# A change to a kernel

A Trainium2 kernel in raw Bass. Each change is traced through the code before it is run; then its result is given, and at the end why.

## The inputs

From the reference program:

~~~python
kernel_name = 'mk_macaron_d1_jaxref_r8_326379'
_drawn_inputs = setup_inputs
def setup_inputs(seed: int=0):
    np.random.seed(seed)
    _w = jnp.asarray
    def _L0_attn_setup():
        import jax, jax.numpy as jnp
        import numpy as np
        H = 16
        G = 4
        MAX_POS = 128
        key = jax.random.key(seed)
        ks = jax.random.split(key, 6)
        B, T, D = (8, 128, 128)
        hd = D // H
        s = 0.02
        return {'x': jax.random.normal(ks[0], (B, T, D), jnp.float32), 'Wq': jax.random.normal(ks[1], (D, D), jnp.float32) * s, 'Wk': jax.random.normal(ks[2], (hd * G, D), jnp.float32) * s, 'Wv': jax.random.normal(ks[3], (hd * G, D), jnp.float32) * s, 'Wo': jax.random.normal(ks[4], (D, D), jnp.float32) * s, 'E': jax.random.normal(ks[5], (2 * MAX_POS - 1, hd), jnp.float32) * s}
    _L0_attn_in = _L0_attn_setup()
    def _L0_ffn_setup():
        import jax, jax.numpy as jnp
        import numpy as np
        D_MODEL = 128
        M = 64
        INNER = 16
        key = jax.random.key(seed)
        ks = jax.random.split(key, 9)
        def init(k, shape, fan_in):
            bound = 1.0 / np.sqrt(fan_in)
            return jax.random.uniform(k, shape, jnp.float32, -bound, bound)
        x = jax.random.normal(ks[0], (16, 512, D_MODEL), dtype=jnp.float32)
        Win = init(ks[1], (D_MODEL, M), D_MODEL)
        bin_ = init(ks[2], (M,), D_MODEL)
        W1 = init(ks[3], (M, INNER), 1)
        b1 = init(ks[4], (M, INNER), 1)
        W2 = init(ks[5], (M, INNER), INNER)
        b2 = init(ks[6], (M,), INNER)
        Wout = init(ks[7], (M, D_MODEL), M)
        bout = init(ks[8], (D_MODEL,), M)
        return {'x': x, 'Win': Win, 'bin_': bin_, 'W1': W1, 'b1': b1, 'W2': W2, 'b2': b2, 'Wout': Wout, 'bout': bout}
    _L0_ffn_in = _L0_ffn_setup()
    _d = {'L0_attn_x': _L0_attn_in['x'], 'L0_attn_Wq': _L0_attn_in['Wq'], 'L0_attn_Wk': _L0_attn_in['Wk'], 'L0_attn_Wv': _L0_attn_in['Wv'], 'L0_attn_Wo': _L0_attn_in['Wo'], 'L0_attn_E': _L0_attn_in['E'], 'L0_ffn_Win': _L0_ffn_in['Win'], 'L0_ffn_bin_': _L0_ffn_in['bin_'], 'L0_ffn_W1': _L0_ffn_in['W1'], 'L0_ffn_b1': _L0_ffn_in['b1'], 'L0_ffn_W2': _L0_ffn_in['W2'], 'L0_ffn_b2': _L0_ffn_in['b2'], 'L0_ffn_Wout': _L0_ffn_in['Wout'], 'L0_ffn_bout': _L0_ffn_in['bout']}
    _x0 = _d['L0_attn_x']
    _d['L0_attn_x'] = jax.random.normal(jax.random.fold_in(jax.random.key(seed), 1), (2, 1024, 128), dtype=_x0.dtype)
    del _x0
    return _d
def setup_inputs(seed=0):
    import zlib
    import numpy as np
    out = dict(_drawn_inputs(seed))
    spreads = {}
    factors = {'L0_attn_Wq': 8.0,
     'L0_attn_Wk': 8.0,
     'L0_attn_Wv': 8.0,
     'L0_attn_Wo': 8.0,
     'L0_attn_E': 8.0,
     'L0_ffn_bin_': 8.0}
    for name, (base, spread) in spreads.items():
        noise = np.random.default_rng([zlib.crc32(name.encode()), seed]).standard_normal(out[name].shape)
        drawn = base * np.exp(spread * noise) if base else spread * noise
        out[name] = jnp.asarray(drawn.astype(out[name].dtype))
    for name, factor in factors.items():
        out[name] = (out[name] * factor).astype(out[name].dtype)
    return out
~~~

## The kernel

This version passes the check below. Parts that the changes do not touch are left out, as marked.

~~~python
from contextlib import ExitStack
import concourse.bass as bass
from concourse import mybir
F32 = mybir.dt.float32
BF16 = mybir.dt.bfloat16
ALU = mybir.AluOpType
ACT = mybir.ActivationFunctionType
AX_X = mybir.AxisListType.X
P = 128
B, T, D = 2, 1024, 128
H, G, HD = 16, 4, 8
REACH = 127
NE = 2 * REACH + 1
M, INNER = 64, 16
EPS = 1e-5
NT = B * T // P
QT = T // P
UNITS = B * H // 2
SETS = 4
BANK = 512
WIN = 3 * P
QEW = 256
SLOT = P + T * QEW + P
Q_PART = (0, 0, 0, 1, 1, 2)
K_PART = (0, 1, 2, 0, 1, 0)
KS = HD * len(Q_PART)
KM = KS + 3
QD = 3 * HD + 3
HB = 64
PE_UNITS, ACT_UNITS = 10, 4
OWN_UNITS = INNER - PE_UNITS - ACT_UNITS
ACT_ORDER = (0, 10, 1, 2, 11, 3, 4, 12, 5, 6, 13, 7, 8, 9)
assert sorted(ACT_ORDER) == list(range(PE_UNITS + ACT_UNITS))
ACT_FIRST = 11
PE_FIRST = sum(j < PE_UNITS for j in ACT_ORDER[:ACT_FIRST])
DVE_UNITS = OWN_UNITS + ACT_UNITS
DVE_ORDER = (14, 10, 11, 15, 12, 13)
S_LEAD = 12
M_LEAD = S_LEAD - 8
Q_LEAD = 20
Q_FIRST = 2 * QT
SLOTS = UNITS * QT
BODY = SETS * QT
LOOP_FROM = QT
LOOPS = (SLOTS - Q_LEAD - LOOP_FROM) // BODY
LOOP_TO = LOOP_FROM + LOOPS * BODY
def wait(eng, sem, value):
    if isinstance(value, int) and value <= 0:
        return
    eng.wait_ge(sem, value)
def hold(eng, passed):
    eng.sem_inc(passed, 1)
def over_slots(eng, slot):
    for n in range(-Q_LEAD, LOOP_FROM):
        slot((0, n), n)
    with eng.Fori(0, LOOPS) as turn:
        for j in range(LOOP_FROM, LOOP_FROM + BODY):
            slot((turn, j), None)
    for n in range(LOOP_TO, SLOTS + 2):
        slot((0, n), n)
def ahead(at, lead):
    return at[0], at[1] + lead
def slot_no(at, times=1, plus=0):
    return at[0] * (BODY * times) + (at[1] * times + plus)
def unit_no(at, times=1, plus=0):
    return at[0] * (SETS * times) + (at[1] // QT * times + plus)
def key_tile(at):
    return at[1] % QT
def set_of(at):
    return at[1] // QT % SETS
def loads_of(at, loads):
    return at[0] * (16 * loads) + 16 * loads * (at[1] // BODY + 1)
def within(static, lead, count=SLOTS):
    return static is None or 0 <= static + lead < count
def macaron_attention(nc, x, w_rows, w_channels, E_t, e_masks, k_shift, b_out, out):
    with ExitStack() as ctx:
        def sb(name, shape, dt):
            return ctx.enter_context(nc.sbuf_tensor(name, shape, dt))
        def sem(name):
            return ctx.enter_context(nc.semaphore(name))
        q_parts = nc.dram_tensor("q_parts", [2 * UNITS, QD, T], BF16, kind="Internal").ap()
        k_parts = nc.dram_tensor("k_parts", [B, 2 * G, 3 * HD, T], BF16, kind="Internal").ap()
        qe_dram = nc.dram_tensor("qe_dram", [SETS * 2, SLOT], F32, kind="Internal").ap()
        ps = ctx.enter_context(nc.psum_tensor("ps", [P, 8, BANK], F32))
        MISC, OUT_BANK, T_BANK, S_BANK = 0, 1, 2, 4
        ident = sb("ident", [P, P], F32)
        x1 = sb("x1", [P, NT, D], F32)
        attn = sb("attn", [P, QT, B * D], F32)
# ... lines 89 to 91 left out
        win, wq, wk = w_row[:, 0:M], w_row[:, at_q:at_k], w_row[:, at_k:at_v]
        wv, wo = w_row[:, at_v:at_o], w_row[:, at_o:at_o + D]
        w_chan = sb("w_chan", [P, 3 * INNER + 2 + D], F32)
        bin_c, w1_c, b1_c = w_chan[:, 0:1], w_chan[:, 1:1 + INNER], w_chan[:, 1 + INNER:1 + 2 * INNER]
        w2_c = w_chan[:, 1 + 2 * INNER:1 + 3 * INNER]
        b2_c, wout = w_chan[:, 1 + 3 * INNER:2 + 3 * INNER], w_chan[:, 2 + 3 * INNER:]
# ... lines 98 to 103 left out
        bias = sb("bias", [P, SETS, 2, QT, WIN], F32)
# ... lines 105 to 119 left out
        used = [0]
        def part(cols, dt=F32):
            words = cols if dt == F32 else cols // 2
            v = room[:, used[0]:used[0] + words]
            used[0] += words
            return v if dt == F32 else v.bitcast(dt)
        def tiles(cols=QT * D):
            return part(cols).rearrange("p (t d) -> p t d", d=D)
        w2_diag = part(PE_UNITS * P).rearrange("p (j n) -> p j n", j=PE_UNITS)
        x_in, xn, xn_t, x_biased = [tiles()], [tiles()], [part(T)], [tiles()]
        hidden = part(4 * BANK).rearrange("p (j t) -> p j t", j=4)
        s_t = part(T).rearrange("p (b t) -> p b t", b=B)
        hidden_dve = part(ACT_UNITS * BANK).rearrange("p (j t) -> p j t", j=ACT_UNITS)
        hidden_own, h_pre = part(BANK), part(BANK)
        g_sum = part(T).rearrange("p (b t) -> p b t", b=B)
        g_t = part(T).rearrange("p (b t) -> p b t", b=B)
        stats = part(NT * 6).rearrange("p (t s) -> p t s", t=NT)
        mean_var = part(NT * 2).rearrange("p (t s) -> p t s", t=NT)
        var_eps = part(NT)
        rstd = part(NT)
        e_rev = part(QEW)
        q_split, k_split = [], []
        for b in range(B):
            if b == 1:
# ... lines 144 to 177 left out
        xnt_by_act = sem("xnt_by_act")
        xnt_by_dve = sem("xnt_by_dve")
        x_biased_ready = sem("x_biased_ready")
        s_in_psum = sem("s_in_psum")
        s_by_act = sem("s_by_act")
# ... lines 183 to 186 left out
        g_step = sem("g_step")
# ... lines 188 to 208 left out
        qe_staged = sem("qe_staged")
# ... lines 210 to 215 left out
        near_done = sem("near_done")
        far_done = sem("far_done")
        row_max_ready = sem("row_max_ready")
        max_in_psum = sem("max_in_psum")
        max_step = sem("max_step")
        max_rows_placed = sem("max_rows_placed")
# ... lines 222 to 227 left out
        attn_ready = sem("attn_ready")
        at_in_psum = sem("at_in_psum")
        at_by_act = sem("at_by_act")
        at_by_dve = sem("at_by_dve")
        proj_in_psum = sem("proj_in_psum")
        x2_ready = sem("x2_ready")
# ... lines 234 to 238 left out
        Q_LOADS, KV_LOADS = 6, 7
        def bank(b, i):
            return 4 * b + i
        def flat(v):
            return v.rearrange("p t d -> p (t d)")
        block = ctx.enter_context(nc.Block())
        def near_tiles(qt):
            return [kt for kt in (qt - 1, qt, qt + 1) if 0 <= kt < QT]
        def bank_of_qe(n):
            return OUT_BANK if n is not None and n < Q_FIRST and n % 2 else MISC
        @block.sync
        def _(sp):
            for c in range(2):
                sp.dma_start(x_in[c], x_dram[:, 8 * c:8 * c + 8, :]).then_inc(x_loaded[c], 16)
            sp.wait_ge(consts_ready, 2)
            sp.dma_start(qe_dram[:, 0:P], zeros[:]).then_inc(pads_written, 16)
# ... lines 255 to 259 left out
            def store_q(b):
                if b == 0:
                    sp.wait_ge(q_split_step, 5)
                else:
                    sp.wait_ge(q_cut_by_act, 3)
                for i in range(3):
                    dst = q_parts[b * H:(b + 1) * H, HD * i:HD * i + HD, :]
                    sp.dma_start(dst, q_split[b][:, i, :]).then_inc(q_stored, 16)
            def store_k(b):
                if b == 0:
                    sp.wait_ge(k_split_step, 5)
                else:
                    sp.wait_ge(k_cut_by_act, 3)
                for i in range(3):
                    dst = k_parts[b, :, HD * i:HD * i + HD, :]
                    sp.dma_start(dst, k_split[b][:, i, :]).then_inc(k_stored, 16)
            def load_q(u, s):
                wait(sp, pv_done, QT * (u - SETS) + QT)
                hold(sp, sp_passed)
                for h in range(2):
                    for i, r in enumerate((0, 3, 5)):
                        times = Q_PART.count(i)
                        end = QD if i == 2 else HD * i + HD
                        src = one(q_parts.rearrange("(u h) r t -> u h r t", h=2)[:, h, HD * i:end, :], u)
                        rows = HB * h + HD * r
                        if times > 1:
                            src = src.rearrange("(o d) t -> o d t", o=1).broadcast_to([times, HD, T])
                        sp.dma_start(q_set[rows:rows + times * (end - HD * i), s, h, :], src).then_inc(q_loaded[s], 16)
            def load_kv(uk, s):
                for h in range(2):
                    for r, n in ((0, 3), (3, 2), (5, 1)):
                        b, g = (uk // G, uk % G)
                        if isinstance(uk, int):
                            src = k_parts[b].rearrange("(v g) r t -> g r v t", g=G)[g, 0:HD * n]
                        else:
                            src = k_parts[bass.ds(b, 1)].rearrange("o (v g) r t -> (o g) r v t", g=G)
                            src = src[bass.ds(g, 1), 0:HD * n].rearrange("o r v t -> (o r) v t")
                        rows = HB * h + HD * r
                        sp.dma_start(k_set[rows:rows + HD * n, s, :, :], src).then_inc(kv_loaded[s], 16)
                v_by_unit = v_all[:].rearrange("p b g k c -> p (b g) (k c)")
                src = v_by_unit[:, uk, :] if isinstance(uk, int) else v_by_unit[:, bass.ds(uk, 1), :]
                dst = v_set[:, s, :, :].rearrange("p k c -> p (k c)")
                if not isinstance(uk, int):
                    dst = v_set[:, s:s + 1, :, :].rearrange("p s k c -> p s (k c)")
                sp.dma_start(dst, src).then_inc(kv_loaded[s], 16)
# ... lines 305 to 311 left out
            def store_qe(u, s, h):
                sp.wait_ge(qe_staged, 8 * u + 4 * h + 4)
                hold(sp, sp_passed)
                wait(sp, bias_loaded[h], 16 * u)
                hold(sp, sp_passed)
                z = 2 * s + h
                dst = qe_dram[z, P:P + T * QEW].rearrange("(t p w) -> p t w", p=P, w=QEW)
                sp.dma_start(dst, qe_stage[:, h, :, :]).then_inc(qe_stored[h], 16)
            def load_skewed(u, s, h):
                sp.wait_ge(qe_stored[h], 16 * u + 16)
                hold(sp, sp_passed)
                wait(sp, st_ready, 4 * QT * (u - SETS + 1))
                hold(sp, sp_passed)
                z = 2 * s + h
                src = bass.AP(qe_dram.tensor, z * SLOT + P - 1, [[QEW - 1, P], [P * QEW, QT], [1, WIN]])
                sp.dma_start(bias[:, s, h, :, :], src).then_inc(bias_loaded[h], 16)
            def max_rows(u, s):
                sp.wait_ge(max_step, 5 * u + 5)
                hold(sp, sp_passed)
                for h in range(2):
                    for i in range(3):
                        row = HB * h + KS + i
                        sp.dma_start(q_set[row:row + 1, s, h, :],
                                     neg_part[QT * h:QT * h + QT, i, :]).then_inc(max_rows_placed, 16)
            def step(i, j, static, uk):
                if within(static, 3, UNITS):
                    load_q(i + 3, (j + 3) % SETS)
                    load_kv(uk, (j + 3) % SETS)
                if within(static, 2, UNITS):
                    store_qe(i + 2, (j + 2) % SETS, 1)
                    load_skewed(i + 2, (j + 2) % SETS, 1)
                if within(static, 1, UNITS):
                    max_rows(i + 1, (j + 1) % SETS)
                if within(static, 3, UNITS):
                    store_qe(i + 3, (j + 3) % SETS, 0)
                    load_skewed(i + 3, (j + 3) % SETS, 0)
# ... lines 348 to 362 left out
            for h in range(2):
                store_qe(1, 1, h)
                load_skewed(1, 1, h)
            store_q(1)
            store_k(1)
            sp.wait_ge(q_stored, 96)
            sp.wait_ge(k_stored, 96)
            sp.wait_ge(v_ready, NT)
            load_q(2, 2)
            load_kv(1, 2)
            max_rows(0, 0)
            store_qe(2, 2, 0)
            load_skewed(2, 2, 0)
            step(0, 0, 0, 1)
            with sp.Fori(0, LOOPS) as turn:
# ... lines 378 to 381 left out
            for c in range(4):
                sp.wait_ge(x_new, 4 + c + 1)
                sp.dma_start(out_dram[:, 4 * c:4 * c + 4, :], xn[c // 2][:, 4 * (c % 2):4 * (c % 2) + 4, :]).then_inc(out_stored, 16)
            sp.wait_ge(out_stored, 64)
        @block.gpsimd
        def _(pool):
            pool.memset(ident[:], 0.0).then_inc(ident_zero, 1)
            pool.wait_ge(ident_zero, 1)
            pool.affine_select(out=ident[:], in_=ident[:], compare_op=ALU.not_equal, fill=1.0, base=0,
# ... lines 391 to 394 left out
            def rstd_of(r):
                for c in range(2):
                    cols = slice(QT * (r % B) + 4 * c, QT * (r % B) + 4 * c + 4)
                    pool.wait_ge(var_ready, 2 * r + c + 1)
                    pool.tensor_tensor(rstd[:, cols], var_eps[:, cols], minus_half[:, cols], ALU.pow
                                       ).then_inc(rstd_ready, 1)
            def diagonals():
                for j in range(PE_UNITS):
                    pool.tensor_scalar(w2_diag[:, j, :], ident[:], w2_c[:, j:j + 1], None, ALU.mult).then_inc(diag_ready, 1)
            def x_biased_of(b, src):
                bout_all = bout[:].rearrange("p (o d) -> p o d", o=1).broadcast_to([P, QT, D])
                pool.tensor_tensor(x_biased[b], src, bout_all, ALU.add).then_inc(x_biased_ready, 1)
# ... lines 407 to 451 left out
            def step(i, j, static):
                if within(static, 2, UNITS):
                    keep_last(i + 2, 1)
                    fix(i + 2, (j + 2) % SETS, 1)
                if static == -2:
                    rests_of_parts()
                if within(static, 3, UNITS):
                    keep_last(i + 3, 0)
                    fix(i + 3, (j + 3) % SETS, 0)
# ... lines 461 to 465 left out
            for i in range(1 + LOOPS * SETS, UNITS):
                step(i, i % SETS, i)
            pool.wait_ge(st_ready, 4 * QT * (UNITS - SETS + 1))
            diagonals()
            for b in range(B):
                rstd_of(4 + b)
            for b in range(B):
                x_biased_of(b, x1[:, QT * b:QT * b + QT, :])
        @block.scalar
        def _(act):
            def xn_t_copy(r):
                b = r % B
                act.wait_ge(xnt_in_psum, 2 * r + 1)
                act.copy(xn_t[b][:, 0:BANK], ps[:, bank(b, 0), :]).then_inc(xnt_by_act, 1)
                if r == 0:
                    act.wait_ge(xnt_in_psum, 2)
                    act.copy(xn_t[b][:, BANK:T], ps[:, bank(b, 1), :]).then_inc(xnt_by_act, 1)
            def s_copy(r):
                act.wait_ge(s_in_psum, r + 1)
                act.activation(s_t[:, r % B, :], ps[:, bank(r % B, 2), :], ACT.Identity, bias=bin_c).then_inc(s_by_act, 1)
            def relus(r, order=ACT_ORDER):
                act.wait_ge(s_by_act, r + 1)
                for j in order:
                    if j < PE_UNITS:
                        n = PE_UNITS * r + j
                        if n >= 4:
                            act.wait_ge(h_used, n - 3)
                        dst, done = hidden[:, n % 4, :], h_by_act
                    else:
                        if r:
                            act.wait_ge(g_step, DVE_UNITS * (r - 1) + DVE_ORDER.index(j) + 1)
                        dst, done = hidden_dve[:, j - PE_UNITS, :], h_for_dve
                    act.activation(dst, s_t[:, r % B, :], ACT.Relu, bias=b1_c[:, j:j + 1],
                                   scale=w1_c[:, j:j + 1]).then_inc(done, 1)
            def projected(b):
                for c in range(2):
                    act.wait_ge(q_in_psum, 2 * b + c + 1)
                    act.mul(q32[b][:, c * BANK:(c + 1) * BANK], ps[:, bank(b, 2 + c), :], (1.0 / HD) ** 0.5
                            ).then_inc(q_scaled, 1)
                for c in range(2):
                    act.wait_ge(k_in_psum, 2 * b + c + 1)
                    act.activation(k32[b][:, c * BANK:(c + 1) * BANK], ps[0:2 * G * HD, bank(b, c), :], ACT.Identity,
                                   bias=kshift[:, 0:1]).then_inc(k_shifted, 1)
            act.dma_start(w_row[:], w_rows).then_inc(rows_loaded, 16)
            act.dma_start(w_chan[:], w_channels).then_inc(channels_loaded, 16)
# ... lines 511 to 525 left out
            def stage_qe(at, qe_bank):
                h, pair = key_tile(at) // 4, key_tile(at) % 4
                act.wait_ge(qe_in_psum, slot_no(at, 1, 1))
                wait(act, qe_stored[h], unit_no(at, 16))
                wait(act, q_last_ready, unit_no(at, 2, h - 1))
                act.copy(qe_stage[:, h, 2 * pair:2 * pair + 2, :].rearrange("p t w -> p (t w)"),
                         ps[:, qe_bank, :]).then_inc(qe_staged, 1)
            def slot(at, static):
                for t in range(4):
# ... lines 535 to 539 left out
                                       ACT.Exp).then_inc(exp_done, 1)
                    if t == 1 and within(static, Q_LEAD) and (static is None or static + Q_LEAD >= Q_FIRST):
                        stage_qe(ahead(at, Q_LEAD), MISC)
            for n in range(QT + QT // 2):
                stage_qe((0, n), bank_of_qe(n))
            xn_t_copy(3)
            projected(1)
# ... lines 547 to 550 left out
            for i in range(3):
                for parts, value, rest, cut, rest_made in ((q_split, q32, q_rest, q_cut_by_act, q_rest_by_pool),
                                                           (k_split, k32, k_rest, k_cut_by_act, k_rest_by_pool)):
                    if i:
                        act.wait_ge(rest_made, i)
                    act.copy(parts[1][:, i, :], (value, rest, value)[i][1]).then_inc(cut, 1)
            over_slots(act, slot)
            for b in range(B):
                act.wait_ge(at_in_psum, 2 * b + 1)
                act.copy(xn_t[b][:, 0:BANK], ps[:, bank(b, 0), :]).then_inc(at_by_act, 1)
            for r in (4, 5):
                xn_t_copy(r)
                s_copy(r - 2)
            relus(2)
            relus(3)
        @block.vector
        def _(dve):
            dve.memset(o_recip[:], 1.0).then_inc(attn_ready, 2)
            dve.memset(q_set[:], 0.0).then_inc(q_cleared, 1)
            def layer_norm(r, src):
                f, b = r // B, r % B
                def statistics(c):
                    if f == 0 and c == 0:
                        dve.wait_ge(x_loaded[b], 16)
                    if f > 0:
                        dve.wait_ge(x_new if f == 1 else x2_ready, 2 * b + c + 1)
                    for t in range(4 * c, 4 * c + 4):
                        dve.bn_stats(stats[:, QT * b + t, :], src[:, t, :]).then_inc(stats_ready, 1)
                statistics(0)
                for c in range(2):
                    if c == 0:
                        statistics(1)
                    for t in range(4 * c, 4 * c + 4):
                        dve.wait_ge(stats_ready, QT * r + t + 1)
                        dve.bn_aggr(mean_var[:, QT * b + t, :], stats[:, QT * b + t, :]).then_inc(mean_ready, 1)
                    cols = slice(QT * b + 4 * c, QT * b + 4 * c + 4)
                    dve.wait_ge(mean_ready, QT * r + 4 * c + 4)
                    dve.tensor_scalar(var_eps[:, cols], mean_var[:, cols, 1:2].rearrange("p t o -> p (t o)"), EPS, None,
                                      ALU.add).then_inc(var_ready, 1)
                for t in range(QT):
                    if t % 4 == 0:
                        dve.wait_ge(rstd_ready, 2 * r + t // 4 + 1)
                    dve.tensor_scalar(xn[b][:, t, :], src[:, t, :], mean_var[:, QT * b + t, 0:1],
                                      rstd[:, QT * b + t:QT * b + t + 1], ALU.subtract, ALU.mult).then_inc(xn_ready, 1)
            def xn_t_copy(r):
                b = r % B
                dve.wait_ge(xnt_in_psum, 2 * r + 2)
                dve.tensor_copy(xn_t[b][:, BANK:T], ps[:, bank(b, 1), :]).then_inc(xnt_by_dve, 1)
            def hidden_sum(r):
                b = r % B
                dve.wait_ge(s_by_act, r + 1)
                for i, j in enumerate(DVE_ORDER):
                    n = DVE_UNITS * r + i
                    if j >= PE_UNITS + ACT_UNITS:
                        own = OWN_UNITS * r + j - PE_UNITS - ACT_UNITS
                        if own:
                            dve.wait_ge(own_step, 2 * own)
                            dve.wait_ge(g_step, n)
                        dve.tensor_scalar(h_pre, s_t[:, b, :], w1_c[:, j:j + 1], b1_c[:, j:j + 1], ALU.mult,
                                          ALU.add).then_inc(own_step, 1)
                        dve.wait_ge(own_step, 2 * own + 1)
                        dve.tensor_scalar(hidden_own, h_pre, 0.0, None, ALU.max).then_inc(own_step, 1)
                        dve.wait_ge(own_step, 2 * own + 2)
                        unit = hidden_own
                    else:
                        dve.wait_ge(h_for_dve, ACT_UNITS * r + j - PE_UNITS + 1)
                        unit = hidden_dve[:, j - PE_UNITS, :]
                    if i == 0:
                        if r >= B:
                            dve.wait_ge(g_ready, r - 1)
                        dve.tensor_scalar(g_sum[:, b, :], unit, w2_c[:, j:j + 1], None, ALU.mult).then_inc(g_step, 1)
                    else:
                        dve.wait_ge(g_step, n)
                        dve.scalar_tensor_tensor(out=g_sum[:, b, :], in0=unit, scalar=w2_c[:, j:j + 1],
                                                 in1=g_sum[:, b, :], op0=ALU.mult, op1=ALU.add).then_inc(g_step, 1)
            def g_total(r):
                b = r % B
                dve.wait_ge(h_used, PE_UNITS * (r + 1))
                dve.wait_ge(g_step, DVE_UNITS * (r + 1))
                dve.scalar_tensor_tensor(out=g_t[:, b, :], in0=ps[:, bank(b, 3), :], scalar=b2_c, in1=g_sum[:, b, :],
                                         op0=ALU.add, op1=ALU.add).then_inc(g_ready, 1)
            def residual(r, dst):
                b = r % B
                dve.wait_ge(x_biased_ready, r + 1)
                for c in range(2):
                    dve.wait_ge(y_in_psum, 2 * r + c + 1)
                    dve.scalar_tensor_tensor(out=flat(dst[:, 4 * c:4 * c + 4, :]), in0=ps[:, bank(b, c), :], scalar=0.5,
                                             in1=flat(x_biased[b][:, 4 * c:4 * c + 4, :]),
                                             op0=ALU.mult, op1=ALU.add).then_inc(x_new, 1)
            def split(parts, value, rest, step):
                dve.tensor_copy(parts[0][:, 0, :], value[0]).then_inc(step, 1)
                dve.wait_ge(step, 1)
                dve.tensor_tensor(rest[0], value[0], parts[0][:, 0, :], ALU.subtract).then_inc(step, 1)
                dve.wait_ge(step, 2)
                dve.tensor_copy(parts[0][:, 1, :], rest[0]).then_inc(step, 1)
                dve.wait_ge(step, 3)
                dve.tensor_tensor(value[0], rest[0], parts[0][:, 1, :], ALU.subtract).then_inc(step, 1)
                dve.wait_ge(step, 4)
                dve.tensor_copy(parts[0][:, 2, :], value[0]).then_inc(step, 1)
# ... lines 650 to 695 left out
            def score_max(at, which):
                s, tile = set_of(at), 2 * key_tile(at) + which
                h, qt, par = tile // QT, tile % QT, s % 2
                near = len(near_tiles(qt)) * P
                first = (near_tiles(qt)[0] - qt + 1) * P
                base = S_BANK + 2 * which
                cols = ps[:, base:base + 2, :].rearrange("p b n -> p (b n)")
                if qt == 0:
                    dve.wait_ge(bias_ready, unit_no(at, 2, h + 1))
                dve.wait_ge(scores_ready, slot_no(at, 2, which + 1))
                wait(dve, near_done, slot_no(at, 2, which - 1))
                dve.tensor_reduce(far_max[:, par, tile:tile + 1], cols[:, near:2 * BANK], AX_X,
                                  ALU.max).then_inc(far_done, 1)
                dve.tensor_tensor_reduce(score_copy[:, tile % 2, 0:near],
                                         cols[:, 0:near],
                                         bias[:, s, h, qt, first:first + near], 1.0, -3.0e38, ALU.add, ALU.max,
                                         near_max[:, par, tile:tile + 1]).then_inc(near_done, 1)
            def unit_max(at):
                par = set_of(at) % 2
                dve.wait_ge(near_done, unit_no(at, 16, 16))
                dve.wait_ge(far_done, unit_no(at, 16, 16))
                dve.tensor_tensor(row_max[:], near_max[:, par, :], far_max[:, par, :], ALU.max).then_inc(row_max_ready, 1)
# ... lines 718 to 759 left out
                    score_max(s_at, 1)
                    if key_tile(s_at) == QT - 1:
                        unit_max(s_at)
            over_slots(dve, slot)
            for b in range(B):
                dve.wait_ge(at_in_psum, 2 * b + 2)
                dve.tensor_copy(xn_t[b][:, BANK:T], ps[:, bank(b, 1), :]).then_inc(at_by_dve, 1)
            for b in range(B):
                for c in range(2):
                    dve.wait_ge(proj_in_psum, 2 * b + c + 1)
                    cols = flat(x1_of[b][:, 4 * c:4 * c + 4, :])
                    dve.tensor_tensor(cols, ps[:, bank(b, 2 + c), :], cols, ALU.add).then_inc(x2_ready, 1)
                layer_norm(4 + b, x1_of[b])
            xn_t_copy(4)
            xn_t_copy(5)
            hidden_sum(2)
            g_total(2)
            hidden_sum(3)
            residual(2, xn[0])
            g_total(3)
            residual(3, xn[1])
        @block.tensor
        def _(pe):
            def transposes(r):
                b = r % B
                for c in range(2):
                    for t in range(4 * c, 4 * c + 4):
                        pe.wait_ge(xn_ready, QT * r + t + 1)
                        last = pe.transpose(ps[:, bank(b, c), P * (t % 4):P * (t % 4) + P], xn[b][:, t, :], ident[:])
                    last.then_inc(xnt_in_psum, 1)
            def copied(r):
                pe.wait_ge(xnt_by_act, r + 2)
                if r:
                    pe.wait_ge(xnt_by_dve, r)
            def bottleneck(r):
                b = r % B
                copied(r if r < B else r + B)
                for h in range(2):
                    last = pe.matmul(ps[M * h:M * h + M, bank(b, 2), :], win, xn_t[b][:, h * BANK:(h + 1) * BANK],
                                     start=True, stop=True)
                last.then_inc(s_in_psum, 1)
            def hidden_sum(r, units=range(PE_UNITS)):
                for j in units:
                    pe.wait_ge(diag_ready, PE_UNITS * (r // B) + j + 1)
                    pe.wait_ge(h_by_act, PE_UNITS * r + j + 1)
                    pe.matmul(ps[:, bank(r % B, 3), :], w2_diag[:, j, :], hidden[:, (PE_UNITS * r + j) % 4, :],
                              start=(j == 0), stop=(j == PE_UNITS - 1)).then_inc(h_used, 1)
            def widen(r):
                b = r % B
                pe.wait_ge(g_ready, r + 1)
                for t in range(QT):
                    rows = slice(M * (t // 4), M * (t // 4) + M)
                    last = pe.matmul(ps[:, bank(b, t // 4), P * (t % 4):P * (t % 4) + P],
                                     g_t[rows, b, P * (t % 4):P * (t % 4) + P], wout[rows, :], start=True, stop=True)
                    if t % 4 == 3:
                        last.then_inc(y_in_psum, 1)
            def project(b):
                copied(B + b)
                for c in range(2):
                    pe.matmul(ps[:, bank(b, 2 + c), :], wq, xn_t[b][:, c * BANK:(c + 1) * BANK],
                              start=True, stop=True).then_inc(q_in_psum, 1)
                for c in range(2):
                    pe.matmul(ps[0:2 * G * HD, bank(b, c), :], wk, xn_t[b][:, c * BANK:(c + 1) * BANK],
                              start=True, stop=True).then_inc(k_in_psum, 1)
                pe.wait_ge(q_scaled, 2 * b + 1)
                for t in range(QT):
                    last = pe.matmul(ps[:, bank(b, 2), 32 * t:32 * t + 32], xn_t[b][:, P * t:P * t + P], wv,
                                     start=True, stop=True)
                last.then_inc(v_in_psum, 1)
# ... lines 829 to 900 left out
            def max_to_rows(at):
                pe.wait_ge(row_max_ready, unit_no(at, 1, 1))
                pe.transpose(ps[0:2 * QT, MISC, 0:P], row_max[:], ident[:]).then_inc(max_in_psum, 1)
            def outputs_to_rows(at):
                pe.wait_ge(o_copied, unit_no(at, 1, 1))
                for c in range(4):
                    last = pe.transpose(ps[:, MISC, P * c:P * c + P], o_raw[:, P * c:P * c + P], ident[:])
                last.then_inc(o_in_psum, 1)
            def misc_free(at, static, of_slot):
                if of_slot and within(static, Q_LEAD):
                    pe.wait_ge(qe_staged, slot_no(at, 1, Q_LEAD + 1))
                elif within(static, Q_LEAD - 1):
                    pe.wait_ge(qe_staged, slot_no(at, 1, Q_LEAD))
            def slot(at, static):
# ... lines 915 to 946 left out
                    max_to_rows(ahead(at, M_LEAD))
                if kt == 1 and within(static, -QT):
                    misc_free(at, static, True)
                    outputs_to_rows(ahead(at, -QT))
                if within(static, 0):
                    exponents(at, 3)
                if within(static, S_LEAD):
                    scores(s_at, 1)
            pe.wait_ge(q_scaled, 2)
            pe.wait_ge(k_shifted, 2)
            pe.wait_ge(e_ready, 3)
            for n in range(QT):
# ... lines 959 to 966 left out
            pe.wait_ge(v_ready, NT)
            over_slots(pe, slot)
            pe.wait_ge(attn_ready, 2 * UNITS + 2)
            for b in range(B):
                for qt in range(QT):
                    last = pe.transpose(ps[:, bank(b, qt // 4), P * (qt % 4):P * (qt % 4) + P],
                                        attn[:, qt, b * D:b * D + D], ident[:])
                    if qt % 4 == 3:
                        last.then_inc(at_in_psum, 1)
            for b in range(B):
                pe.wait_ge(at_by_act, b + 1)
                pe.wait_ge(at_by_dve, b + 1)
                for t in range(QT):
                    last = pe.matmul(ps[:, bank(b, 2 + t // 4), P * (t % 4):P * (t % 4) + P],
                                     xn_t[b][:, P * t:P * t + P], wo, start=True, stop=True)
                    if t % 4 == 3:
                        last.then_inc(proj_in_psum, 1)
            for b in range(B):
                transposes(4 + b)
                bottleneck(2 + b)
            hidden_sum(2)
            widen(2)
            hidden_sum(3)
            widen(3)
def kernel(L0_attn_x, L0_attn_Wq, L0_attn_Wk, L0_attn_Wv, L0_attn_Wo, L0_attn_E, L0_ffn_Win, L0_ffn_bin_,
# ... lines 992 to 996 left out
    E = np.asarray(L0_attn_E)
    win, wq, wk, wv, wo = (np.asarray(L0_ffn_Win), np.asarray(L0_attn_Wq).T, np.asarray(L0_attn_Wk).T,
                           np.asarray(L0_attn_Wv).T, np.asarray(L0_attn_Wo).T)
# ... lines 1000 to 1005 left out
    arrays = {
# ... lines 1007 to 1009 left out
        "E_t": np.tile(E[::-1].T, (P // HD, 1)),
        "e_masks": masks,
        "k_shift": np.concatenate([np.tile(E[NE - 1], G), np.tile(E[0], G)])[:, None],
# ... lines 1013 to 1016 left out
    for name, a in arrays.items():
        a = np.ascontiguousarray(a)
        feeds[f"in_{name}"] = a
        args.append(nc.dram_tensor(f"in_{name}", a.shape, my.dt.from_np(a.dtype), kind="ExternalInput").ap())
    args.append(nc.dram_tensor("out", [B * T, D], F32, kind="ExternalOutput").ap())
# ... lines 1022 to 1025 left out
~~~

## The check

Each version is built for the chip and then run in the instruction-level simulator with its race detector on. The run must end, and the outputs must be finite and agree with the reference within bounds. A version can fail by a data race, a semaphore race, a deadlock, NaN or inf, wrong values, a read of memory that it has not written, or a refusal by the build. The simulator fills memory that was never written with NaN and refuses most reads of bytes that still belong to an earlier tile. The race detector takes semaphore waits and drains, with what follows from them, as order. Queue order serves between TensorE's matmuls and transposes, except in the row-tile case below; on another engine it does not order a compute instruction's write after an earlier compute instruction's read, whatever the distance. It also counts as data races, when nothing orders them, two engines on one PSUM bank and 32-partition quadrant, reads included; two matmuls from different row tiles of one tiling mode into one bank and quadrant; and two Pool instructions in which different Q7 cores both read or both write the same 16 partitions, the cores being counted from each operand's start partition. A wait on an engine's compute instruction covers its earlier compute instructions. Most reads of SBUF or PSUM bytes last written under another tensor's name are refused, padding included.

## Change 1, to the kernel above

~~~diff
--- before.py
+++ after.py
@@ -44,6 +44,14 @@
 LOOP_FROM = QT
 LOOPS = (SLOTS - Q_LEAD - LOOP_FROM) // BODY
 LOOP_TO = LOOP_FROM + LOOPS * BODY
+AT_SLOT = SLOTS - Q_LEAD
+NORM_SLOT = SLOTS - S_LEAD - 1
+XNT_SLOT = NORM_SLOT + 2
+S_SLOT = XNT_SLOT + 1
+RELU_SLOT = S_SLOT + 2
+RELU_SLOTS = len(ACT_ORDER) // 2
+SUM_SLOT = RELU_SLOT + RELU_SLOTS
+assert SUM_SLOT < SLOTS
 def wait(eng, sem, value):
     if isinstance(value, int) and value <= 0:
         return
@@ -126,17 +134,19 @@
         def tiles(cols=QT * D):
             return part(cols).rearrange("p (t d) -> p t d", d=D)
         w2_diag = part(PE_UNITS * P).rearrange("p (j n) -> p j n", j=PE_UNITS)
-        x_in, xn, xn_t, x_biased = [tiles()], [tiles()], [part(T)], [tiles()]
+        xn, xn_t, x_biased = [tiles()], [part(T)], [tiles()]
         hidden = part(4 * BANK).rearrange("p (j t) -> p j t", j=4)
-        s_t = part(T).rearrange("p (b t) -> p b t", b=B)
         hidden_dve = part(ACT_UNITS * BANK).rearrange("p (j t) -> p j t", j=ACT_UNITS)
         hidden_own, h_pre = part(BANK), part(BANK)
-        g_sum = part(T).rearrange("p (b t) -> p b t", b=B)
-        g_t = part(T).rearrange("p (b t) -> p b t", b=B)
+        s_t, g_sum, g_t = [part(BANK)], [part(BANK)], [part(BANK)]
         stats = part(NT * 6).rearrange("p (t s) -> p t s", t=NT)
         mean_var = part(NT * 2).rearrange("p (t s) -> p t s", t=NT)
         var_eps = part(NT)
         rstd = part(NT)
+        x_in = [tiles()]
+        assert used[0] <= 2 * 2 * QT * WIN
+        for room_of_b in (s_t, g_sum, g_t):
+            room_of_b.append(part(BANK))
         e_rev = part(QEW)
         q_split, k_split = [], []
         for b in range(B):
@@ -239,6 +249,10 @@
         Q_LOADS, KV_LOADS = 6, 7
         def bank(b, i):
             return 4 * b + i
+        def norm_bank(r, i):
+            return bank(r % B if r < 2 * B else 1 - r % B, i)
+        def ffn_bank(r, i):
+            return bank(r % B if r < B else 1 - r % B, i)
         def flat(v):
             return v.rearrange("p t d -> p (t d)")
         block = ctx.enter_context(nc.Block())
@@ -363,15 +377,15 @@
             for h in range(2):
                 store_qe(1, 1, h)
                 load_skewed(1, 1, h)
+            load_q(2, 2)
+            load_kv(1, 2)
             store_q(1)
             store_k(1)
+            max_rows(0, 0)
+            store_qe(2, 2, 0)
             sp.wait_ge(q_stored, 96)
             sp.wait_ge(k_stored, 96)
             sp.wait_ge(v_ready, NT)
-            load_q(2, 2)
-            load_kv(1, 2)
-            max_rows(0, 0)
-            store_qe(2, 2, 0)
             load_skewed(2, 2, 0)
             step(0, 0, 0, 1)
             with sp.Fori(0, LOOPS) as turn:
@@ -469,20 +483,19 @@
             diagonals()
             for b in range(B):
                 rstd_of(4 + b)
-            for b in range(B):
                 x_biased_of(b, x1[:, QT * b:QT * b + QT, :])
         @block.scalar
         def _(act):
             def xn_t_copy(r):
                 b = r % B
                 act.wait_ge(xnt_in_psum, 2 * r + 1)
-                act.copy(xn_t[b][:, 0:BANK], ps[:, bank(b, 0), :]).then_inc(xnt_by_act, 1)
+                act.copy(xn_t[b][:, 0:BANK], ps[:, norm_bank(r, 0), :]).then_inc(xnt_by_act, 1)
                 if r == 0:
                     act.wait_ge(xnt_in_psum, 2)
                     act.copy(xn_t[b][:, BANK:T], ps[:, bank(b, 1), :]).then_inc(xnt_by_act, 1)
             def s_copy(r):
                 act.wait_ge(s_in_psum, r + 1)
-                act.activation(s_t[:, r % B, :], ps[:, bank(r % B, 2), :], ACT.Identity, bias=bin_c).then_inc(s_by_act, 1)
+                act.activation(s_t[r % B], ps[:, ffn_bank(r, 2), :], ACT.Identity, bias=bin_c).then_inc(s_by_act, 1)
             def relus(r, order=ACT_ORDER):
                 act.wait_ge(s_by_act, r + 1)
                 for j in order:
@@ -495,7 +508,7 @@
                         if r:
                             act.wait_ge(g_step, DVE_UNITS * (r - 1) + DVE_ORDER.index(j) + 1)
                         dst, done = hidden_dve[:, j - PE_UNITS, :], h_for_dve
-                    act.activation(dst, s_t[:, r % B, :], ACT.Relu, bias=b1_c[:, j:j + 1],
+                    act.activation(dst, s_t[r % B], ACT.Relu, bias=b1_c[:, j:j + 1],
                                    scale=w1_c[:, j:j + 1]).then_inc(done, 1)
             def projected(b):
                 for c in range(2):
@@ -540,6 +553,20 @@
                                        ACT.Exp).then_inc(exp_done, 1)
                     if t == 1 and within(static, Q_LEAD) and (static is None or static + Q_LEAD >= Q_FIRST):
                         stage_qe(ahead(at, Q_LEAD), MISC)
+                if static is not None:
+                    last_pass(static)
+            def last_pass(n):
+                if n in (AT_SLOT, AT_SLOT + 1):
+                    c = n - AT_SLOT
+                    act.wait_ge(at_in_psum, c + 1)
+                    act.copy(xn_t[0][:, c * BANK:(c + 1) * BANK], ps[:, MISC, :]).then_inc(at_by_act, 1)
+                if n == XNT_SLOT:
+                    xn_t_copy(4)
+                if n == S_SLOT + 1:
+                    s_copy(2)
+                if RELU_SLOT <= n < SUM_SLOT:
+                    i = 2 * (n - RELU_SLOT)
+                    relus(2, ACT_ORDER[i:i + 2])
             for n in range(QT + QT // 2):
                 stage_qe((0, n), bank_of_qe(n))
             xn_t_copy(3)
@@ -555,13 +582,10 @@
                         act.wait_ge(rest_made, i)
                     act.copy(parts[1][:, i, :], (value, rest, value)[i][1]).then_inc(cut, 1)
             over_slots(act, slot)
-            for b in range(B):
-                act.wait_ge(at_in_psum, 2 * b + 1)
-                act.copy(xn_t[b][:, 0:BANK], ps[:, bank(b, 0), :]).then_inc(at_by_act, 1)
-            for r in (4, 5):
-                xn_t_copy(r)
-                s_copy(r - 2)
-            relus(2)
+            act.wait_ge(at_in_psum, 3)
+            act.copy(xn_t[1][:, 0:BANK], ps[:, bank(0, 0), :]).then_inc(at_by_act, 1)
+            xn_t_copy(5)
+            s_copy(3)
             relus(3)
         @block.vector
         def _(dve):
@@ -595,7 +619,7 @@
             def xn_t_copy(r):
                 b = r % B
                 dve.wait_ge(xnt_in_psum, 2 * r + 2)
-                dve.tensor_copy(xn_t[b][:, BANK:T], ps[:, bank(b, 1), :]).then_inc(xnt_by_dve, 1)
+                dve.tensor_copy(xn_t[b][:, BANK:T], ps[:, norm_bank(r, 1), :]).then_inc(xnt_by_dve, 1)
             def hidden_sum(r):
                 b = r % B
                 dve.wait_ge(s_by_act, r + 1)
@@ -606,7 +630,7 @@
                         if own:
                             dve.wait_ge(own_step, 2 * own)
                             dve.wait_ge(g_step, n)
-                        dve.tensor_scalar(h_pre, s_t[:, b, :], w1_c[:, j:j + 1], b1_c[:, j:j + 1], ALU.mult,
+                        dve.tensor_scalar(h_pre, s_t[b], w1_c[:, j:j + 1], b1_c[:, j:j + 1], ALU.mult,
                                           ALU.add).then_inc(own_step, 1)
                         dve.wait_ge(own_step, 2 * own + 1)
                         dve.tensor_scalar(hidden_own, h_pre, 0.0, None, ALU.max).then_inc(own_step, 1)
@@ -618,23 +642,23 @@
                     if i == 0:
                         if r >= B:
                             dve.wait_ge(g_ready, r - 1)
-                        dve.tensor_scalar(g_sum[:, b, :], unit, w2_c[:, j:j + 1], None, ALU.mult).then_inc(g_step, 1)
+                        dve.tensor_scalar(g_sum[b], unit, w2_c[:, j:j + 1], None, ALU.mult).then_inc(g_step, 1)
                     else:
                         dve.wait_ge(g_step, n)
-                        dve.scalar_tensor_tensor(out=g_sum[:, b, :], in0=unit, scalar=w2_c[:, j:j + 1],
-                                                 in1=g_sum[:, b, :], op0=ALU.mult, op1=ALU.add).then_inc(g_step, 1)
+                        dve.scalar_tensor_tensor(out=g_sum[b], in0=unit, scalar=w2_c[:, j:j + 1],
+                                                 in1=g_sum[b], op0=ALU.mult, op1=ALU.add).then_inc(g_step, 1)
             def g_total(r):
                 b = r % B
                 dve.wait_ge(h_used, PE_UNITS * (r + 1))
                 dve.wait_ge(g_step, DVE_UNITS * (r + 1))
-                dve.scalar_tensor_tensor(out=g_t[:, b, :], in0=ps[:, bank(b, 3), :], scalar=b2_c, in1=g_sum[:, b, :],
+                dve.scalar_tensor_tensor(out=g_t[b], in0=ps[:, ffn_bank(r, 3), :], scalar=b2_c, in1=g_sum[b],
                                          op0=ALU.add, op1=ALU.add).then_inc(g_ready, 1)
             def residual(r, dst):
                 b = r % B
                 dve.wait_ge(x_biased_ready, r + 1)
                 for c in range(2):
                     dve.wait_ge(y_in_psum, 2 * r + c + 1)
-                    dve.scalar_tensor_tensor(out=flat(dst[:, 4 * c:4 * c + 4, :]), in0=ps[:, bank(b, c), :], scalar=0.5,
+                    dve.scalar_tensor_tensor(out=flat(dst[:, 4 * c:4 * c + 4, :]), in0=ps[:, ffn_bank(r, c), :], scalar=0.5,
                                              in1=flat(x_biased[b][:, 4 * c:4 * c + 4, :]),
                                              op0=ALU.mult, op1=ALU.add).then_inc(x_new, 1)
             def split(parts, value, rest, step):
@@ -760,22 +784,32 @@
                     score_max(s_at, 1)
                     if key_tile(s_at) == QT - 1:
                         unit_max(s_at)
+                if static is not None:
+                    last_pass(static)
+            def add_attention(b, c, from_bank):
+                dve.wait_ge(proj_in_psum, 2 * b + c + 1)
+                cols = flat(x1_of[b][:, 4 * c:4 * c + 4, :])
+                dve.tensor_tensor(cols, ps[:, from_bank, :], cols, ALU.add).then_inc(x2_ready, 1)
+            def last_pass(n):
+                if n in (AT_SLOT + 2, AT_SLOT + 3):
+                    add_attention(0, n - AT_SLOT - 2, MISC)
+                if n == NORM_SLOT:
+                    layer_norm(4, x1_of[0])
+                if n == XNT_SLOT:
+                    xn_t_copy(4)
+                if n == RELU_SLOT + 1:
+                    hidden_sum(2)
+                if n == SUM_SLOT:
+                    g_total(2)
             over_slots(dve, slot)
-            for b in range(B):
-                dve.wait_ge(at_in_psum, 2 * b + 2)
-                dve.tensor_copy(xn_t[b][:, BANK:T], ps[:, bank(b, 1), :]).then_inc(at_by_dve, 1)
-            for b in range(B):
-                for c in range(2):
-                    dve.wait_ge(proj_in_psum, 2 * b + c + 1)
-                    cols = flat(x1_of[b][:, 4 * c:4 * c + 4, :])
-                    dve.tensor_tensor(cols, ps[:, bank(b, 2 + c), :], cols, ALU.add).then_inc(x2_ready, 1)
-                layer_norm(4 + b, x1_of[b])
-            xn_t_copy(4)
+            dve.wait_ge(at_in_psum, 4)
+            dve.tensor_copy(xn_t[1][:, BANK:T], ps[:, bank(0, 1), :]).then_inc(at_by_dve, 1)
+            for c in range(2):
+                add_attention(1, c, bank(0, 2 + c))
+            layer_norm(5, x1_of[1])
             xn_t_copy(5)
-            hidden_sum(2)
-            g_total(2)
+            residual(2, xn[0])
             hidden_sum(3)
-            residual(2, xn[0])
             g_total(3)
             residual(3, xn[1])
         @block.tensor
@@ -785,7 +819,7 @@
                 for c in range(2):
                     for t in range(4 * c, 4 * c + 4):
                         pe.wait_ge(xn_ready, QT * r + t + 1)
-                        last = pe.transpose(ps[:, bank(b, c), P * (t % 4):P * (t % 4) + P], xn[b][:, t, :], ident[:])
+                        last = pe.transpose(ps[:, norm_bank(r, c), P * (t % 4):P * (t % 4) + P], xn[b][:, t, :], ident[:])
                     last.then_inc(xnt_in_psum, 1)
             def copied(r):
                 pe.wait_ge(xnt_by_act, r + 2)
@@ -795,22 +829,22 @@
                 b = r % B
                 copied(r if r < B else r + B)
                 for h in range(2):
-                    last = pe.matmul(ps[M * h:M * h + M, bank(b, 2), :], win, xn_t[b][:, h * BANK:(h + 1) * BANK],
+                    last = pe.matmul(ps[M * h:M * h + M, ffn_bank(r, 2), :], win, xn_t[b][:, h * BANK:(h + 1) * BANK],
                                      start=True, stop=True)
                 last.then_inc(s_in_psum, 1)
             def hidden_sum(r, units=range(PE_UNITS)):
                 for j in units:
                     pe.wait_ge(diag_ready, PE_UNITS * (r // B) + j + 1)
                     pe.wait_ge(h_by_act, PE_UNITS * r + j + 1)
-                    pe.matmul(ps[:, bank(r % B, 3), :], w2_diag[:, j, :], hidden[:, (PE_UNITS * r + j) % 4, :],
+                    pe.matmul(ps[:, ffn_bank(r, 3), :], w2_diag[:, j, :], hidden[:, (PE_UNITS * r + j) % 4, :],
                               start=(j == 0), stop=(j == PE_UNITS - 1)).then_inc(h_used, 1)
             def widen(r):
                 b = r % B
                 pe.wait_ge(g_ready, r + 1)
                 for t in range(QT):
                     rows = slice(M * (t // 4), M * (t // 4) + M)
-                    last = pe.matmul(ps[:, bank(b, t // 4), P * (t % 4):P * (t % 4) + P],
-                                     g_t[rows, b, P * (t % 4):P * (t % 4) + P], wout[rows, :], start=True, stop=True)
+                    last = pe.matmul(ps[:, ffn_bank(r, t // 4), P * (t % 4):P * (t % 4) + P],
+                                     g_t[b][rows, P * (t % 4):P * (t % 4) + P], wout[rows, :], start=True, stop=True)
                     if t % 4 == 3:
                         last.then_inc(y_in_psum, 1)
             def project(b):
@@ -947,11 +981,50 @@
                     max_to_rows(ahead(at, M_LEAD))
                 if kt == 1 and within(static, -QT):
                     misc_free(at, static, True)
+                    if static is not None and static > AT_SLOT:
+                        pe.wait_ge(x2_ready, 2)
                     outputs_to_rows(ahead(at, -QT))
                 if within(static, 0):
                     exponents(at, 3)
                 if within(static, S_LEAD):
                     scores(s_at, 1)
+                if static is not None:
+                    last_pass(static)
+            def attention_t(b, c, to_bank):
+                for qt in range(4 * c, 4 * c + 4):
+                    last = pe.transpose(ps[:, to_bank, P * (qt % 4):P * (qt % 4) + P],
+                                        attn[:, qt, b * D:b * D + D], ident[:])
+                last.then_inc(at_in_psum, 1)
+            def project_out(b, c, to_bank):
+                for t in range(4 * c, 4 * c + 4):
+                    last = pe.matmul(ps[:, to_bank, P * (t % 4):P * (t % 4) + P],
+                                     xn_t[b][:, P * t:P * t + P], wo, start=True, stop=True)
+                last.then_inc(proj_in_psum, 1)
+            def last_pass(n):
+                if n == AT_SLOT:
+                    pe.wait_ge(qe_staged, SLOTS)
+                    pe.wait_ge(attn_ready, UNITS + 2)
+                    attention_t(0, 0, MISC)
+                if n == AT_SLOT + 1:
+                    pe.wait_ge(at_by_act, 1)
+                    attention_t(0, 1, MISC)
+                if n == AT_SLOT + 2:
+                    pe.wait_ge(at_by_act, 2)
+                    project_out(0, 0, MISC)
+                if n == AT_SLOT + 3:
+                    pe.wait_ge(x2_ready, 1)
+                    project_out(0, 1, MISC)
+                if n == XNT_SLOT:
+                    pe.wait_ge(near_done, 2 * SLOTS)
+                    pe.wait_ge(far_done, 2 * SLOTS)
+                    transposes(4)
+                if n == S_SLOT:
+                    bottleneck(2)
+                if RELU_SLOT < n <= SUM_SLOT:
+                    i = 2 * (n - RELU_SLOT - 1)
+                    hidden_sum(2, [j for j in ACT_ORDER[i:i + 2] if j < PE_UNITS])
+                if n == SUM_SLOT + 1:
+                    widen(2)
             pe.wait_ge(q_scaled, 2)
             pe.wait_ge(k_shifted, 2)
             pe.wait_ge(e_ready, 3)
@@ -967,25 +1040,14 @@
             pe.wait_ge(v_ready, NT)
             over_slots(pe, slot)
             pe.wait_ge(attn_ready, 2 * UNITS + 2)
-            for b in range(B):
-                for qt in range(QT):
-                    last = pe.transpose(ps[:, bank(b, qt // 4), P * (qt % 4):P * (qt % 4) + P],
-                                        attn[:, qt, b * D:b * D + D], ident[:])
-                    if qt % 4 == 3:
-                        last.then_inc(at_in_psum, 1)
-            for b in range(B):
-                pe.wait_ge(at_by_act, b + 1)
-                pe.wait_ge(at_by_dve, b + 1)
-                for t in range(QT):
-                    last = pe.matmul(ps[:, bank(b, 2 + t // 4), P * (t % 4):P * (t % 4) + P],
-                                     xn_t[b][:, P * t:P * t + P], wo, start=True, stop=True)
-                    if t % 4 == 3:
-                        last.then_inc(proj_in_psum, 1)
-            for b in range(B):
-                transposes(4 + b)
-                bottleneck(2 + b)
-            hidden_sum(2)
-            widen(2)
+            for c in range(2):
+                attention_t(1, c, bank(0, c))
+            pe.wait_ge(at_by_act, 3)
+            pe.wait_ge(at_by_dve, 1)
+            for c in range(2):
+                project_out(1, c, bank(0, 2 + c))
+            transposes(5)
+            bottleneck(3)
             hidden_sum(3)
             widen(3)
 def kernel(L0_attn_x, L0_attn_Wq, L0_attn_Wk, L0_attn_Wv, L0_attn_Wo, L0_attn_E, L0_ffn_Win, L0_ffn_bin_,
~~~

### Trace

1. Hunks in order.
 - Constants: SLOTS=128, so AT_SLOT=108, NORM_SLOT=115, XNT_SLOT=117, S_SLOT=118, RELU_SLOT=120, RELU_SLOTS=7, SUM_SLOT=127.
 - `room` is repacked: `x_in` moves behind `rstd`; `s_t`, `g_sum`, `g_t` become lists whose second members follow `x_in`.
 - `norm_bank` and `ffn_bank` are new bank maps.
 - SP: `load_q(2, 2)`, `load_kv(1, 2)`, `max_rows(0, 0)`, `store_qe(2, 2, 0)` move above the waits for `q_stored`, `k_stored`, `v_ready`.
 - Pool: `x_biased_of` joins the `rstd_of` loop.
 - ACT, DVE, PE: `last_pass(n)` runs batch 0's projection, norm and FFN inside static slots 108 to 128, with MISC (bank 0) as work bank. The tails shrink to batch 1.
 - PE: `outputs_to_rows` gains a wait on `x2_ready` when static > 108.

2. Are all `last_pass` slots static? LOOPS = 100//32 = 3, LOOP_TO = 8+96 = 104, and the last loop covers 104 to 129. Slots 108 to 128 all occur, each with an int `static`. In the first static loop n is below 8, so nothing fires. This closes.

3. Room sizes in words: w2_diag 1280, xn 2304, xn_t 3328, x_biased 4352, hidden 6400, hidden_dve 8448, hidden_own and h_pre 9472, three 512-word parts 11008, stats to rstd 11168, x_in 12192. The limit is 2·2·8·384 = 12288, so the assert holds. If `room` lies over `bias` (its definition is left out), this is sets 0 and 1, each 6144 words. The second members lie from 12192 on, mostly in set 2.

4. Are sets 0 and 1 free when batch 0's tail writes them? Units 12 and 13 use them, with slots 96 to 111. ACT writes `xn_t[0]` after `at_in_psum`, at PE slot 108, past unit 12. DVE writes `stats` and `xn[0]` at slot 115, after its own waits for `proj_in_psum` 1 and 2. The second comes from PE slot 111, after `exponents(at, 3)` of unit 13. PE matmuls complete in program order, as the Trainium skill's TensorE page states, so those reads are covered. Pool's `diagonals` still wait on `st_ready` 416.

5. Does the move of `stats` into set 1's h=1 half (9216 to 12288) clash with `load_skewed(1, 1, 1)`? That load follows `qe_staged` 16. The printed ACT loop stages slots 0 to 11 only, then `xn_t_copy(3)`; slots 12 to 15 fall outside the printed calls, so they are staged in left-out lines. `xn_t_copy(3)` needs transposes of all of `layer_norm(3)`. The order appears to hold, though the staging lines are left out.

6. SP moves: unit 2 belongs to batch 0, so `load_q(2, 2)` and `load_kv(1, 2)` need only batch 0's stores and V tiles. The waits before the first loads are left out. `load_skewed(2, 2, 0)`, which overwrites set 2, stays behind the three waits. `max_rows(0, 0)` still follows `store_q(1)`. No cycle shows.

7. New waits in the projection: `attn_ready` starts at 2 and ends at 34, two per unit; UNITS+2 = 18 is eight units, batch 0. PE 108 to ACT 108 (`at_by_act` 1), PE 109 to ACT 109, PE 110 to DVE 110 (`x2_ready` 1), PE 111 to DVE 111 (`x2_ready` 2) is a proper ping-pong on MISC. `qe_staged` 128 is reached at ACT slot 107. These waits order ACT's staging copies and the projection readers.

8. Who else uses MISC near slot 108? `max_to_rows` writes `ps[0:2 * QT, MISC, 0:P]`. Its condition on `kt` is left out, but the numbers bound it. The last score of a unit at lead 12 falls at slot n with (n+12)%8 = 7, so n%8 = 3. `max_to_rows(ahead(at, M_LEAD))` with lead 4 names that same unit only for n%8 from 4 to 7. For unit 14 the scores end at slot 107, and the transposition falls in 108, 109, 110 or 111.

9. Take slot 108 (kt = 4). PE issues the max transposition for unit 14 into MISC, then `exponents`, then `scores(s_at, 1)`, then `last_pass(108)`: `pe.wait_ge(qe_staged, SLOTS)`, `pe.wait_ge(attn_ready, UNITS + 2)`, `attention_t(0, 0, MISC)`. The maxima must be read from MISC after `max_in_psum`, ahead of `max_step`. ACT's `qe_staged` 128 belongs to slot 107, before that transposition, and `attn_ready` 18 belongs to unit 7. Neither covers the reader.

10. Could `scores(s_at, 1)` cover it? Its banks are 6 and 7, and their previous reader is `score_max` of slot 107, which = 1. A wait on that covers DVE instructions up to slot 107, before a max read that depends on PE slot 108. The body of `scores` is left out, so an extra wait cannot be excluded. In earlier slots a query matmul follows into MISC at the next slot, so its guard may be tied to that matmul. At 108 none is issued, since 108+20 = 128 is out of range.

11. Take slots 109 to 111 instead. At 109 the max transposition precedes `pe.wait_ge(at_by_act, 1)`, and no printed wait there orders it after ACT's copy of the first attention half. `misc_free` emits nothing there: 109+19 = 128 fails `within`. At 110 or 111 it would likewise precede the wait for the previous MISC reader. Each placement lacks a printed guard; `x2_ready` 2 was added only for `kt == 1`, first at 113.

12. Remaining places. `transposes(4)` writes banks 4 and 5 after `near_done` and `far_done` 256. FFN 2 uses banks 6 and 7, FFN 3 banks 2 and 3, with the tail behind `attn_ready` 34. `s_t[b]`, `g_t[b]` are SBUF views with legal rows 0 to 63 and 64 to 127. ACT relus run at 120 to 126 in pairs and PE consumes one slot later. `h_used` n-3 for j=4 is 21, met by j=0 at PE slot 121.

13. DVE's `hidden_sum(2)` at slot 121 blocks until ACT's slot 126. PE's `outputs_to_rows` at 121 needs `o_copied` 15. If that copy is issued by DVE no later than slot 121 there is no cycle; the copy's slot is left out. All scores end at 115, so nothing else printed waits on DVE.

14. Weighing. The riskiest access is the write of `attention_t(0, 0, MISC)` against the reader of unit 14's transposed maxima. No printed wait orders them, and the other possible placements of the transposition fare no better. It would be reported as a PSUM data race in bank 0, quadrant 0. A left-out wait in `slot` or `scores` could close it, so the forecast is not certain. A deadlock through `hidden_sum(2)` ranks second.

Verdict before the run: it fails with a data race (chance of passing: 42 in 100).

### Result

The version failed with a data race.

~~~text
PsumBankConflict: PSUM bank conflict (core 0): DVE READ(ps) and the earlier PE WRITE(ps) both use PSUM bank 0, partitions 0-31, and nothing orders them: the earlier instruction is PE instruction #3019 and engine DVE is only synchronized with PE instructions through #3009.
Prior Instruction I-6481 :  PE Matmult out=[dt.float32@ps_set+384:[[4096, 128], [1, 128]]] in=[dt.float32@ident_set:[[128, 128], [1, 128]], dt.float32@attn_set+768:[[2048, 128], [1, 128]]] start_tensor_calc=True stop_tensor_calc=True is_transpose=True tile_size=(128, 128) tile_position=(0, 0)  update:S[at_in_psum]++1
Current Instruction I-3639 : DVE TensorScalarPtr wait:S[max_rows_placed]>=1344 out=[dt.float32@neg_max_set:[[384, 16], [1, 128]]] in=[dt.float32@ps_set:[[4096, 16], [1, 128]], -1] op0=AluOpType.mult reverse0=False op1=AluOpType.bypass reverse1=False apply_transpose=False is_tensor_scalar_addr=False is_scalar_tensor_tensor=False is_tensor_tensor_scan=False negate_second_output=False  update:S[max_step]++1
~~~

## Trying a fix

Step 9 found it. `max_rows_placed` 1344 is 96 times 14, so DVE I-3639 negates unit 14's maxima; PE #3019, reading `attn_set+768`, is the last transpose of `attention_t(0, 0, MISC)`. PE must wait at AT_SLOT for that reader's `max_step`, likely 5·14+1 = 71.

~~~diff
--- before.py
+++ after.py
@@ -1005,4 +1005,5 @@
                     pe.wait_ge(qe_staged, SLOTS)
                     pe.wait_ge(attn_ready, UNITS + 2)
+                    pe.wait_ge(max_step, unit_no((0, AT_SLOT + M_LEAD), 5, 1))
                     attention_t(0, 0, MISC)
                 if n == AT_SLOT + 1:
~~~

The wait puts the DVE read before the first write of `attention_t(0, 0, MISC)`. DVE reached that read synchronized with PE only through #3009, so the wait should close no cycle. It assumes that the negation is the first of unit 14's five steps. Unit 15's maxima come after the projection's last use of MISC. A later deadlock around `hidden_sum(2)` at slot 121 could still show, but passing is likelier. Chance of passing: 80 in 100.

The patched version passed the check.

The run bears out the wait for `max_step` 71: it cures the fault, ordering DVE's read before PE's write; the patched version was not run on a chip. That the negation comes first among unit 14's five steps was assumed, since those lines are left out; the pass shows that 71 covers the reader. No other printed place needs mending.

## Why change 1 failed

The check's rule decides: two engines may not use one PSUM bank and quadrant unordered. Before the change, the attention transposes came after `over_slots` and `attn_ready` 34. The Trainium skill's PSUM page says that such a TensorE write meeting a VectorE read raises `PSUM_COLLISION` and mostly gives the reader wrong data. A chip could go wrong on overlap, or if the write came first and replaced the maxima (not run).

The trace in hindsight. The forecast was right, by the reported cause. Step 9 decided it: neither wait at slot 108 covers the reader of unit 14's maxima.

Step 13 is false twice. "blocks until ACT's slot 126": the last ACT unit that DVE needs is j = 13, at index 10 of `ACT_ORDER`, so slot 125. "nothing else printed waits on DVE": `widen(2)` at slot 128 waits for `g_ready` 3.

Steps 8 to 11 rested on left-out placement and on `scores`. The patched version settles the placement: PE waits for unit 14's `max_step` at the end of slot 108 and the run ends, so the max transposition cannot come later. The failed run shows that no left-out wait in `scores` covered the reader. The feared deadlock of step 13 is not met, since the patched version keeps those lines. Steps 5 and 6 also rested on left-out lines.

Smaller statements are false or incomplete as well. Step 1: "The tails shrink to batch 1" does not hold for DVE, whose tail keeps `residual(2, xn[0])`, and `MISC` is the work bank of the projection alone. Step 5: `xn_t_copy(3)` on ACT waits for `xnt_in_psum` 7, which is the transposes of tiles 0 to 3, not of all of `layer_norm(3)`. Step 8: lead 4 names unit 14 for slots 108 to 115, so n%8 from 0 to 3 was possible too; only the runs exclude slots 112 to 115, and the words of step 14 that the other possible placements fare no better were argued for 109 to 111 alone. Step 12 leaves out the banks of `widen`: 4 and 5 for FFN 2, 0 and 1 for FFN 3.

To carry over. When work is moved into slots that still share a PSUM bank and quadrant with a running pipeline, list every pending access to it by another engine, reads and writes alike, and see that a wait orders each before the first new access. The wait may be on that access itself, on a later compute instruction of its engine, or on something that is ordered after it.
